# A change to a kernel

A Trainium2 kernel in Tile for eight cores. Each change is traced through the code before it is run; then its result is given, and at the end why.

## The inputs

From the reference program:

~~~python
kernel_name = 'mk_sandwich_d1_jaxref_r4_922294'
~~~

The reference program's inputs, by name, type and shape, before any split over the cores:

~~~text
L0_attn_x: bfloat16 [4, 2048, 256]
L0_attn_w_q: bfloat16 [256, 256]
L0_attn_w_k: bfloat16 [256, 256]
L0_attn_w_v: bfloat16 [256, 256]
L0_attn_w_o: bfloat16 [256, 256]
L0_attn_b_o: bfloat16 [256]
L0_ffn_gate_w: bfloat16 [8, 256]
L0_ffn_gate_b: bfloat16 [8]
L0_ffn_w1: bfloat16 [8, 512, 256]
L0_ffn_b1: bfloat16 [8, 512]
L0_ffn_w3: bfloat16 [8, 512, 256]
L0_ffn_b3: bfloat16 [8, 512]
L0_ffn_w2: bfloat16 [8, 256, 256]
L0_ffn_b2: bfloat16 [8, 256]
L0_ffn_sw1: bfloat16 [512, 256]
L0_ffn_sb1: bfloat16 [512]
L0_ffn_sw3: bfloat16 [512, 256]
L0_ffn_sb3: bfloat16 [512]
L0_ffn_sw2: bfloat16 [256, 256]
L0_ffn_sb2: bfloat16 [256]
~~~

## The kernel

This version passes the check below.

~~~python
from collections import deque
import numpy as np
import concourse.bass as bass
import concourse.tile as tile
from concourse import mybir
from concourse.kernels.custom_comms.mesh import tile_mesh_allgather_device
F32 = mybir.dt.float32
BF = mybir.dt.bfloat16
I32 = mybir.dt.int32
AF = mybir.ActivationFunctionType
OP = mybir.AluOpType
AX = mybir.AxisListType
D = 256
S = 2048
NQ = 1024
NE = 8
BIG = 3.0e38
ALL = [list(range(8))]
def input_shard_spec():
    e = ("core_a", "core_b", "hbm")
    return {
        "L0_attn_x": (("core_a", "core_b"), None, None),
        "L0_ffn_w1": (e, None, None),
        "L0_ffn_w3": (e, None, None),
        "L0_ffn_w2": (e, None, None),
        "L0_ffn_sw1": (e, None),
        "L0_ffn_sw3": (e, None),
        "L0_ffn_sw2": (e, None),
        "L0_ffn_b1": (e, None),
        "L0_ffn_b3": (e, None),
        "L0_ffn_sb1": (e,),
        "L0_ffn_sb3": (e,),
    }
def _key_tok(kt, c):
    p = np.arange(128)
    i = 64 * kt + (p % 64)
    return 2 * i + np.where(p < 64, c, 1 - c)
def _masks():
    m = np.zeros((2, 128, 192), np.float32)
    for c in range(2):
        k = _key_tok(2, c)[:, None]
        t = 2 * (128 + np.arange(64))[None, :] + c
        m[c, :, 0:64] = np.where(k <= t, BIG, 0.0)
        k = _key_tok(1, c)[:, None]
        t = 2 * np.arange(128)[None, :] + c
        m[c, :, 64:192] = np.where((k <= t) | ((k < 196) & (t < 196)), BIG, 0.0)
    return m
def _consts():
    c = np.zeros((128, 257), np.float32)
    c[:, 0:128] = np.eye(128)
    for j in range(4):
        c[32 * j + 16, 128 + 32 * j:128 + 32 * j + 32] = 1.0
        c[32 * j + 16, 256] = 1.0
    return c
def kernel(tc, ins, outs):
    nc = tc.nc
    nc_v, nc_s, nc_t, nc_g = nc.vector, nc.scalar, nc.tensor, nc.gpsimd
    x_in = ins["L0_attn_x"]
    out = outs[0]
    pid = nc.partition_id()
    par = pid % 2
    opar = 1 - par
    mask_d = nc.inline_tensor(_masks(), name="mask_c")
    const_d = nc.inline_tensor(_consts(), name="const_c")
    with tc.sbuf_pool(name="w", bufs=1) as wp, tc.sbuf_pool(name="mo", bufs=2) as mp, \
            tc.psum_pool(name="sc", bufs=2) as scp, tc.psum_pool(name="hp", bufs=2) as hp, \
            tc.psum_pool(name="yp", bufs=1) as yp, tc.psum_pool(name="vp", bufs=1) as vp, \
            tc.sbuf_pool(name="pp", bufs=10) as ppool:
        tmpc = tc.sbuf_pool(name="tmp", bufs=1)
        tp = tmpc.__enter__()
        xk = wp.tile([128, 16, D], BF, name="xk")
        xv = x_in[0].rearrange("(k i two) d -> two i k d", i=64, two=2)
        def load_x(a):
            nc.sync.dma_start(xk[0:64, a:a + 4, :], xv[bass.ds(par, 1), :, a:a + 4, :].rearrange("o i k d -> (o i) k d"))
            nc.sync.dma_start(xk[64:128, a:a + 4, :], xv[bass.ds(opar, 1), :, a:a + 4, :].rearrange("o i k d -> (o i) k d"))
        cst = wp.tile([128, 257], BF, name="cst")
        nc_g.dma_start(cst[:], const_d[:, :])
        load_x(0)
        wn = tp.tile([128, 4, 2, D], BF, name="wn")
        for n, k in enumerate(("w_q", "w_k", "w_v", "w_o")):
            nc.scalar.dma_start(wn[:, n], ins["L0_attn_" + k].rearrange("(a p) d -> p a d", p=128))
        en = tp.tile([128, 2, 4, D], BF, name="en")
        bcol = tp.tile([128, 2, 4, 1], BF, name="bcol")
        e2 = tp.tile([128, 2, D], BF, name="e2")
        sn = tp.tile([64, 2, D], BF, name="sn")
        scol = tp.tile([64, 2, 1], BF, name="scol")
        s2 = tp.tile([32, D], BF, name="s2")
        for n in range(2):
            k = ("1", "3")[n]
            ev_ = ins["L0_ffn_w" + k][0].rearrange("(a p two) d -> two p a d", p=128, two=2)
            bv_ = ins["L0_ffn_b" + k][0].rearrange("(a p two) -> two p a", p=128, two=2)
            sv = ins["L0_ffn_sw" + k].rearrange("(p two) d -> two p d", two=2)
            sb_ = ins["L0_ffn_sb" + k].rearrange("(p two) -> two p", two=2)
            for q in range(2):
                nc.scalar.dma_start(en[:, n, 2 * q:2 * q + 2], ev_[q])
                nc.sync.dma_start(bcol[:, n, 2 * q:2 * q + 2], bv_[q][:, :, None])
                nc.scalar.dma_start(sn[32 * q:32 * q + 32, n], sv[q])
                nc.sync.dma_start(scol[32 * q:32 * q + 32, n], sb_[q][:, None])
        nc.scalar.dma_start(e2[:], ins["L0_ffn_w2"][0].rearrange("(a p) f -> p a f", p=128))
        nc.scalar.dma_start(s2[:], ins["L0_ffn_sw2"][:, :])
        for a in range(4, 16, 4):
            load_x(a)
        xo = wp.tile([128, 8, D], BF, name="xo")
        xq = x_in[0].rearrange("(k i two) d -> two i k d", i=128, two=2)
        nc.sync.dma_start(xo[:], xq[bass.ds(par, 1)].rearrange("o i k d -> (o i) k d"))
        kone = wp.tile([128, 1], F32, name="kone")
        nc_v.tensor_copy(kone[:], cst[:, 256:257])
        msk = wp.tile([128, 192], BF, name="msk")
        nc_g.dma_start(msk[:], mask_d[bass.ds(par, 1), :, :].rearrange("o p f -> (o p) f"))
        ident = cst[:, 0:128]
        sel = cst[:, 128:256]
        gn = tp.tile([8, D], BF, name="gn")
        nc_g.dma_start(gn[:], ins["L0_ffn_gate_w"][:, :])
        gb = wp.tile([128, 8], F32, name="gb")
        nc_g.dma_start(gb[:], ins["L0_ffn_gate_b"][None, :].to_broadcast([128, 8]))
        b2n = wp.tile([9, D], BF, name="b2n")
        nc_g.dma_start(b2n[0:8], ins["L0_ffn_b2"][:, :])
        nc_g.dma_start(b2n[8:9], ins["L0_ffn_sb2"][None, :])
        def hb(shape, dt, name):
            return hp.tile(shape, dt, name=name, tag="h")
        def big(shape, dt, name):
            return scp.tile(shape, dt, name=name, tag="sc")
        ev = [0]
        def evac(o, i, bias=None):
            ev[0] += 1
            if ev[0] % 2 == 0:
                if bias is None:
                    nc_s.copy(o, i)
                else:
                    nc_s.activation(o, i, AF.Identity, bias=bias)
            else:
                if bias is None:
                    nc_v.tensor_copy(o, i)
                else:
                    nc_v.tensor_scalar(o, i, bias, None, OP.add)
        def rstd(v, n, tagp):
            ve = mp.tile([128, n], F32, name=tagp + "ve")
            y = mp.tile([128, n], F32, name=tagp + "y")
            t = mp.tile([128, n], F32, name=tagp + "t")
            nc_v.tensor_scalar(ve[:], v, 1e-5, None, OP.add)
            nc_v.tensor_scalar(y[:].bitcast(I32), ve[:].bitcast(I32), 1, None, OP.logical_shift_right)
            nc_v.tensor_scalar(y[:].bitcast(I32), y[:].bitcast(I32), -1.0, 1597463007.0, OP.mult, OP.add)
            for _ in range(3):
                nc_v.scalar_tensor_tensor(t[:], y[:], -0.5, y[:], OP.mult, OP.mult)
                nc_v.tensor_tensor(t[:], t[:], ve[:], OP.mult)
                nc_v.scalar_tensor_tensor(y[:], t[:], 1.5, y[:], OP.add, OP.mult)
            return y
        def stats(srcs, tagp):
            n = len(srcs)
            bs = mp.tile([128, n, 6], F32, name=tagp + "bs")
            mv = mp.tile([128, n, 2], F32, name=tagp + "mv")
            for i, s_ in enumerate(srcs):
                nc_v.bn_stats(bs[:, i, :], s_)
                nc_v.bn_aggr(mv[:, i, :], bs[:, i, :])
            return mv, rstd(mv[:, :, 1], n, tagp)
        wqk = wp.tile([128, 2, 2, 512], BF, name="wqk")
        nc_g.memset(wqk[:], 0.0)
        wv = wp.tile([128, 2, D], BF, name="wv")
        wo = wp.tile([128, 4, D], BF, name="wo")
        won = tp.tile([128, 2, 16, 32], BF, name="won")
        nc_g.memset(won[:], 0.0)
        KT = wp.tile([128, 4, S], BF, name="KT")
        QT = wp.tile([128, 4, NQ], BF, name="QT")
        V = wp.tile([128, 16, 16, 32], BF, name="V")
        nc_g.memset(V[:, :, :, 16:32], 0.0)
        nc_g.memset(V[:, :, :, 16:17], 1.0)
        def prep_attn():
            for n in (1, 0, 2):
                ps = big([128, 2, 2, 128], BF, "wtp")
                for dk in range(2):
                    for a in range(2):
                        nc_t.transpose(ps[:, dk, a, :], wn[:, n, a, 128 * dk:128 * dk + 128], ident)
                if n < 2:
                    for dk in range(2):
                        evac(wqk[:, n, dk].rearrange("p (h m) -> p h m", m=32)[:, :, 0:16],
                             ps[:, dk].rearrange("p a (h m) -> p (a h) m", m=16))
                else:
                    evac(wv[:].rearrange("p a f -> p (a f)"), ps[:].rearrange("p k a f -> p (k a f)"))
        def prep_wo():
            nc_v.tensor_copy(won[:, :, :, 0:16], wn[:, 3].rearrange("p a (h m) -> p a h m", m=16))
            for b in range(2):
                ps = hb([128, 2, 2, 128], BF, "wtp2")
                for g in range(2):
                    for a in range(2):
                        nc_t.transpose(ps[:, g, a, :], won[:, a].rearrange("p h m -> p (h m)")[:, 128 * (2 * b + g):128 * (2 * b + g) + 128], ident)
                evac(wo[:, 2 * b:2 * b + 2].rearrange("p g o -> p (g o)"), ps[:].rearrange("p g a o -> p (g a o)"))
            nc.sync.dma_start(wo[16:17, 0, :], ins["L0_attn_b_o"][None, :])
        def stage(a):
            ps_ = big if a == 0 else hb
            mv, rs = stats([xk[:, 4 * a + i, :] for i in range(4)], "l1")
            yield
            xl = mp.tile([128, 4, D], BF, name="xl")
            for i in range(4):
                eng = nc_v if a == 0 or i % 2 else nc_g
                eng.tensor_scalar(xl[:, i], xk[:, 4 * a + i], mv[:, i, 0:1], rs[:, i:i + 1], OP.subtract, OP.mult)
            yield
            xT = mp.tile([128, 2, 512], BF, name="xT")
            ps = ps_([128, 2, 4, 128], BF, "xtp")
            for i in range(4):
                for dk in range(2):
                    nc_t.transpose(ps[:, dk, i, :], xl[:, i, 128 * dk:128 * dk + 128], ident)
            for dk in range(2):
                evac(xT[:, dk], ps[:, dk].rearrange("p u f -> p (u f)"))
            yield
            c0 = 512 * a
            xq_ = [xT[:, dk].rearrange("p (k f) -> p k f", f=128)[:, :, 0:64] for dk in range(2)]
            for g in range(4):
                ps = ps_([128, 512], F32, "kps")
                for dk in range(2):
                    nc_t.matmul(ps[:], wqk[:, 1, dk, 128 * g:128 * g + 128], xT[:, dk], start=dk == 0, stop=dk == 1)
                evac(KT[:, g, c0:c0 + 512], ps[:], kone[:, 0:1])
                if g % 2:
                    yield
            for g in range(0, 4, 2):
                ps = ps_([128, 2, 256], F32, "qps")
                for w in range(2):
                    for dk in range(2):
                        nc_t.matmul(ps[:, w], wqk[:, 0, dk, 128 * (g + w):128 * (g + w) + 128], xq_[dk], start=dk == 0, stop=dk == 1)
                evac(QT[:, g:g + 2, 256 * a:256 * a + 256], ps[:])
            yield
            for u in range(0, 4, 2):
                ps = ps_([128, 2, D], F32, "vps")
                for w in range(2):
                    for dk in range(2):
                        nc_t.matmul(ps[:, w], xT[:, dk, 128 * (u + w):128 * (u + w) + 128], wv[:, dk], start=dk == 0, stop=dk == 1)
                evac(V[:, 4 * a + u:4 * a + u + 2, :, 0:16], ps[:].rearrange("p w (h m) -> p w h m", m=16))
            yield
        WC = 2880
        mine = tp.tile([128, WC], BF, name="mine")
        wall = wp.tile([128, 8, WC], BF, name="wall")
        wsh = wp.tile([128, 2, 2, 2, 256], BF, name="wsh")
        gT = wp.tile([128, 2, 8], BF, name="gT")
        def prep_experts():
            ec0 = tp.tile([128, 2, 4], F32, name="ec0")
            nc_v.tensor_copy(ec0[:], en[:, :, :, 0])
            for n in range(2):
                for t in range(4):
                    nc_v.tensor_scalar(en[:, n, t], en[:, n, t], ec0[:, n, t:t + 1], None, OP.subtract)
            nc_v.tensor_copy(en[:, :, :, 0:1], bcol[:])
            sc0 = tp.tile([64, 2], F32, name="sc0")
            nc_v.tensor_copy(sc0[:], sn[:, :, 0])
            for n in range(2):
                nc_v.tensor_scalar(sn[:, n], sn[:, n], sc0[:, n:n + 1], None, OP.subtract)
            nc_v.tensor_copy(sn[:, :, 0:1], scol[:])
            for n in range(2):
                for dk in range(2):
                    ps = hb([128, 4, 128], BF, "etp")
                    for t in range(4):
                        nc_t.transpose(ps[:, t], en[:, n, t, 128 * dk:128 * dk + 128], ident)
                    evac(mine[:, 1024 * n + 512 * dk:1024 * n + 512 * dk + 512], ps[:].rearrange("p t f -> p (t f)"))
            ps = hb([128, 2, 2, 128], BF, "etp2")
            for fk in range(2):
                for a in range(2):
                    nc_t.transpose(ps[:, fk, a], e2[:, a, 128 * fk:128 * fk + 128], ident)
            evac(mine[:, 2048:2560], ps[:].rearrange("p k a f -> p (k a f)"))
            ps = hb([128, 320], BF, "etp3")
            for n in range(2):
                for dk in range(2):
                    o_ = 128 * n + 64 * dk
                    nc_t.transpose(ps[:, o_:o_ + 64], sn[:, n, 128 * dk:128 * dk + 128], ident[0:64, 0:64])
            for fk in range(2):
                nc_t.transpose(ps[:, 256 + 32 * fk:256 + 32 * fk + 32], s2[:, 128 * fk:128 * fk + 128], ident[0:32, 0:32])
            evac(mine[:, 2560:2880], ps[:])
            tile_mesh_allgather_device(tc, wall[:], mine[:], "R p f -> S p R f", replica_groups=ALL)
        def prep_rest():
            ps = hb([128, 2, 8], BF, "gtp")
            for dk in range(2):
                nc_t.transpose(ps[:, dk], gn[:, 128 * dk:128 * dk + 128], ident[0:8, 0:8])
            nc_v.tensor_copy(gT[:], ps[:])
            for n in range(2):
                for dk in range(2):
                    for q in range(2):
                        o_ = 2560 + 128 * n + 64 * dk + 32 * q
                        nc_g.tensor_copy(wsh[:, n, dk, q].rearrange("p (r f) -> p r f", f=32), wall[:, :, o_:o_ + 32])
        def w13(e, n, dk, par_, half):
            if e < 8:
                o_ = 1024 * n + 512 * dk + 256 * par_ + 128 * half
                return wall[:, e, o_:o_ + 128]
            return wsh[:, n, dk, par_, 128 * half:128 * half + 128]
        def w2(e, fk):
            if e < 8:
                return wall[:, e, 2048 + 256 * fk:2048 + 256 * fk + 256]
            return wall[:, :, 2816 + 32 * fk:2816 + 32 * fk + 32]
        outt = wp.tile([128, 8, D], BF, name="outt")
        cw_d = nc.dram_tensor("cw_d", [4, 8, 256], BF)
        def ffn(c, ctx):
            q0, nq, T = 256 * c, 256, 2
            tail = c == 3
            at = hb([128, T, D], F32, "at")
            for t in range(T):
                for hg in range(4):
                    nc_t.matmul(at[:, t], ctx[hg][:, 128 * t:128 * t + 128], wo[:, hg], start=hg == 0, stop=hg == 3)
            mv, rs = stats([at[:, t] for t in range(T)], "l2")
            x1 = mp.tile([128, T, D], F32, name="x1")
            for t in range(T):
                nc_v.tensor_scalar(x1[:, t], at[:, t], mv[:, t, 0:1], rs[:, t:t + 1], OP.subtract, OP.mult)
            yield
            (nc_v if tail else nc_g).tensor_tensor(x1[:], x1[:], xo[:, q0 // 128:q0 // 128 + T], OP.add)
            yield
            mv, rs = stats([x1[:, t] for t in range(T)], "l3")
            xt = mp.tile([128, T, D], BF, name="xt")
            for t in range(T):
                (nc_v if tail else nc_g).tensor_scalar(xt[:, t], x1[:, t], mv[:, t, 0:1], rs[:, t:t + 1], OP.subtract, OP.mult)
            yield
            xtT = mp.tile([128, 2, nq], BF, name="xtT")
            ps = hb([128, 2, T, 128], BF, "xtps")
            for t in range(T):
                for dk in range(2):
                    nc_t.transpose(ps[:, dk, t], xt[:, t, 128 * dk:128 * dk + 128], ident)
            nc_v.tensor_copy(xtT[:].rearrange("p k f -> p (k f)"), ps[:].rearrange("p k t f -> p (k t f)"))
            yield
            lg = hb([128, T, 8], F32, "lg")
            for t in range(T):
                for dk in range(2):
                    nc_t.matmul(lg[:, t], xtT[:, dk, 128 * t:128 * t + 128], gT[:, dk], start=dk == 0, stop=dk == 1)
            nc_v.memset(xtT[0:1, 0, :], 1.0)
            mx = mp.tile([128, T, 1], F32, name="mx")
            pr = mp.tile([128, T, 8], F32, name="pr")
            bi = mp.tile([128, T, 8], F32, name="bi")
            m8 = mp.tile([128, T, 8], F32, name="m8")
            su = mp.tile([128, T, 1], F32, name="su")
            cwb = mp.tile([128, T, 9], BF, name="cwb")
            nc_g.memset(cwb[:, :, 8:9], 1.0)
            nc_v.tensor_reduce(out=mx[:, :, 0], in_=lg[:], axis=AX.X, op=OP.max)
            nc_v.tensor_tensor(pr[:], lg[:], mx[:].to_broadcast([128, T, 8]), OP.subtract)
            nc_s.activation(pr[:], pr[:], AF.Exp)
            nc_v.tensor_reduce(out=su[:, :, 0], in_=pr[:], axis=AX.X, op=OP.add)
            nc_v.reciprocal(su[:], su[:])
            nc_v.tensor_tensor(pr[:], pr[:], su[:].to_broadcast([128, T, 8]), OP.mult)
            nc_v.tensor_tensor(bi[:], pr[:], gb[:, None, :].to_broadcast([128, T, 8]), OP.add)
            for t in range(T):
                nc_v.max(m8[:, t], bi[:, t])
            nc_v.tensor_tensor(bi[:], bi[:], m8[:, :, 1:2].to_broadcast([128, T, 8]), OP.is_ge)
            nc_v.tensor_tensor(cwb[:, :, 0:8], bi[:], pr[:], OP.mult)
            yield
            cwT = mp.tile([9, nq], BF, name="cwT")
            ps = hb([9, T, 128], BF, "cwt")
            for t in range(T):
                nc_t.transpose(ps[:, t], cwb[:, t], ident)
            nc_v.tensor_copy(cwT[:], ps[:].rearrange("p t f -> p (t f)"))
            cwB = mp.tile([128, 8, nq], BF, name="cwB")
            nc.sync.dma_start(cw_d[c], cwT[0:8, :])
            nc.sync.dma_start(cwB[:], cw_d[c:c + 1].to_broadcast([128, 8, nq]))
            yield
            y = yp.tile([128, T, D], F32, name="y", tag="y")
            for t in range(T):
                nc_t.matmul(y[:, t], cwT[:, 128 * t:128 * t + 128], b2n[:], start=t == 0, stop=False)
            def down(e, a_, last):
                for t in range(T):
                    for fk in range(2):
                        nc_t.matmul(y[:, t], a_[:, fk, 128 * t:128 * t + 128], w2(e, fk), start=False, stop=last and fk == 1 and t == 1)
            prev = None
            for e in (8, 0, 1, 2, 3, 4, 5, 6, 7):
                pe = mp.tile([128, 2, 2, nq], BF, name="pe")
                for half in range(2):
                    h3 = hb([128, 2, nq], F32, "h3")
                    for q in range(2):
                        for dk in range(2):
                            nc_t.matmul(h3[:, q], w13(e, 1, dk, q, half), xtT[:, dk], start=dk == 0, stop=dk == 1)
                    h1 = hb([128, 2, nq], F32, "h1")
                    for q in range(2):
                        for dk in range(2):
                            nc_t.matmul(h1[:, q], w13(e, 0, dk, q, half), xtT[:, dk], start=dk == 0, stop=dk == 1)
                    hs = mp.tile([128, 2, nq], BF, name="hs")
                    nc_s.copy(hs[:], h3[:])
                    nc_v.tensor_tensor(pe[:, :, half], h1[:], hs[:], OP.mult)
                    if half == 0 and prev is not None:
                        down(*prev, False)
                    if half == 0:
                        yield
                nc_v.tensor_scalar(pe[:], pe[:], 7.0, None, OP.min)
                th = mp.tile([128, 2, nq], BF, name="th")
                nc_s.activation(th[:], pe[:, 0], AF.Tanh, scale=0.851)
                nc_v.tensor_scalar(pe[:, 1], pe[:, 1], -7.0, 1.0, OP.max, OP.add)
                nc_g.tensor_tensor(pe[:, 0], pe[:, 0], pe[:, 1], OP.mult)
                if e < 8:
                    nc_v.tensor_scalar(th[:], th[:], 1.0, 0.5, OP.add, OP.mult)
                    nc_g.tensor_tensor(th[:], th[:], cwB[:, e:e + 1, :].to_broadcast([128, 2, nq]), OP.mult)
                else:
                    nc_v.tensor_scalar(th[:], th[:], 1.0, 0.5, OP.add, OP.mult)
                aa = mp.tile([128, 2, nq], BF, name="aa")
                nc_v.tensor_tensor(aa[:], th[:], pe[:, 0], OP.mult)
                prev = (e, aa)
                yield
            down(*prev, True)
            mv, rs = stats([y[:, t] for t in range(T)], "l4")
            ln = mp.tile([128, T, D], F32, name="ln")
            for t in range(T):
                nc_v.tensor_scalar(ln[:, t], y[:, t], mv[:, t, 0:1], rs[:, t:t + 1], OP.subtract, OP.mult)
            (nc_v if tail else nc_g).tensor_tensor(outt[:, q0 // 128:q0 // 128 + T], ln[:], x1[:], OP.add)
            yield
        FFN_STEPS = 6 + 18 + 1
        slots = []
        for c in range(4):
            slots.append((c, None, [(hg, 4 * c + 2, 128, 128, 128 * hg) for hg in range(4)]))
            if c == 0:
                slots.append((c, None, [(hg, 3, 192, 64, 64 * hg) for hg in range(4)]))
            for hg in range(4):
                for k in range(2 * c):
                    slots.append((c, hg, [(hg, 2 * k, 0, 256, 0), (hg, 2 * k + 1, 0, 256, 256)]))
                if c == 0:
                    slots.append((c, hg, [(hg, 0, 0, 256, 0), (hg, 1, 0, 256, 256)]))
                else:
                    slots.append((c, hg, [(hg, 4 * c, 0, 256, 256), (hg, 4 * c + 3, 192, 64, 0), (hg, 4 * c + 1, 64, 192, 64)]))
        def mtt(ap, m):
            nc_v.tensor_tensor(ap, ap, m, OP.min)
        def mask(P, c, hg, blocks):
            if hg is None:
                w_ = blocks[0][3]
                for b in range(2):
                    v = P[:, b, 0:4 * w_].rearrange("p (g f) -> p g f", f=w_)[:, :, 0:64]
                    mtt(v, msk[:, None, 0:64].to_broadcast([128, 4, 64]))
            elif c == 0:
                mtt(P[:, :, 256:384], msk[:, None, 64:192].to_broadcast([128, 2, 128]))
            elif blocks[0][1] == 4 * c:
                mtt(P[:, :, 256:320], msk[:, None, 0:64].to_broadcast([128, 2, 64]))
                mtt(P[:, 0, 0:128].rearrange("p (g f) -> p g f", f=64), msk[:, None, 0:64].to_broadcast([128, 2, 64]))
                mtt(P[:, 1, 0:128].rearrange("p (g f) -> p g f", f=64), msk[:, None, 0:64].to_broadcast([128, 2, 64]))
        pvt = [None]
        ctxs = {}
        edge = {}
        def pv(c, hg, blocks, Ps):
            todo = [(b_, Ps) for b_ in blocks]
            first = blocks[0][1] == 0
            last = c == 0 or blocks[0][1] == 4 * c
            if first:
                pvt[0] = vp.tile([128, 2, 256], F32, name="pv", tag="pv")
            if last:
                todo += [(b_, P_) for b_, P_ in edge[c] if b_[0] == hg]
            t = pvt[0]
            for n, ((_, kt, lo, w_, off), P_) in enumerate(todo):
                for j in range(4):
                    nc_t.matmul(t[32 * j:32 * j + 32, 0, lo:256], V[:, kt, 4 * hg + j, :], P_[j // 2][:, j % 2, off:off + w_],
                                start=kt == 0, stop=last and n == len(todo) - 1)
            if last:
                cs = mp.tile([128, 256], BF, name="cs")
                nc_v.tensor_copy(cs[:], t[:, 0])
                nc_t.matmul(t[:, 1], sel, cs[:], start=True, stop=True)
                rc = mp.tile([128, 256], F32, name="rc")
                nc_v.reciprocal(rc[:], t[:, 1])
                cn = mp.tile([128, 256], BF, name=f"cn{hg}")
                (nc_v if c == 3 and hg == 3 else nc_g).tensor_tensor(cn[:], cs[:], rc[:], OP.mult)
                ctxs.setdefault(c, []).append(cn)
                if hg == 3:
                    bgq.append(ffn(c, ctxs[c]))
        bgq = deque()
        def bg(n):
            while n > 0 and bgq:
                if next(bgq[0], StopIteration) is StopIteration:
                    bgq.popleft()
                else:
                    n -= 1
        prep_attn()
        s0 = stage(0)
        next(s0)
        next(s0)
        next(s0)
        prep_experts()
        for _ in s0:
            pass
        prep_wo()
        pend = []
        st = None
        nper = {c: sum(1 for s_ in slots if s_[0] == c) for c in range(4)}
        credit, cur = 0.0, -1
        rate = FFN_STEPS * 3 / (nper[1] + nper[2] + nper[3])
        for c, hg, blocks in slots:
            if c != cur:
                cur = c
                if st is not None:
                    for _ in st:
                        pass
                    st = None
                if c < 3:
                    st = stage(c + 1)
                    qrate = 7.0 / (nper[c] - 2)
                    qcredit = 0.0
                if c == 1:
                    prep_rest()
            Ps = []
            wid = sum(b_[3] for b_ in blocks)
            for h2 in range(2):
                sc = big([128, 2, 512], F32, "sc")
                P = ppool.tile([128, 2, 512], BF, name="P" if hg is not None else "PL", bufs=8 if hg is not None else 4)
                Ps.append(P)
                for g, kt, lo, w_, off in blocks:
                    for b in range(2):
                        j = 2 * h2 + b
                        nc_t.matmul(sc[:, b, off:off + w_], KT[32 * j:32 * j + 32, g, 128 * kt:128 * kt + 128],
                                    QT[32 * j:32 * j + 32, g, 256 * c + lo:256 * c + 256], start=True, stop=True)
                nc_s.activation(P[:, :, 0:wid], sc[:, :, 0:wid], AF.Exp, scale=0.25)
                mask(P, c, hg, blocks)
            if hg is None:
                edge.setdefault(c, []).extend((b_, Ps) for b_ in blocks)
            else:
                pend.append((c, hg, blocks, Ps))
            if len(pend) >= 3:
                for p_ in pend[:2]:
                    pv(*p_)
                pend = pend[2:]
            qcredit += qrate
            while qcredit >= 1 and st is not None:
                qcredit -= 1
                if next(st, StopIteration) is StopIteration:
                    st = None
            if c > 0:
                credit += rate
                k = int(credit)
                credit -= k
                bg(k)
        for p_ in pend:
            pv(*p_)
        bg(1000)
        od = nc.dram_tensor("od", [128, 8 * D], BF)
        ga = nc.dram_tensor("ga", [8, 128, 8 * D], BF)
        nc.sync.dma_start(od[:, :], outt[:].rearrange("p k d -> p (k d)"))
        tile_mesh_allgather_device(tc, ga[:, :, :], od[:, :], replica_groups=ALL)
        with tc.If(pid == 0):
            for r in range(8):
                ov = out[r // 2].rearrange("(k p two) d -> two p k d", p=128, two=2)[r % 2]
                (nc.sync if r % 2 == 0 else nc.scalar).dma_start(ov, ga[r].rearrange("p (k d) -> p k d", d=D))
        tmpc.__exit__(None, None, None)
~~~

## The check

Each version is built for the chip and then run in the instruction-level simulator with its race detector on. The run must end, and the outputs must be finite and agree with the reference within bounds. A version can fail by a data race, a semaphore race, a deadlock, NaN or inf, wrong values, a read of memory that it has not written, or a refusal by the build. The simulator fills memory that was never written with NaN and refuses most reads of bytes that still belong to an earlier tile. Tile gives a tile its slot at its first write; tiles of one tag take their slots in the order in which the code first writes them, while other ready work may be reordered; a deadlock over slots is found when the kernel is built.

## Change 1, to the kernel above

~~~diff
--- before.py
+++ after.py
@@ -286,6 +286,8 @@
         def ffn(c, ctx):
             q0, nq, T = 256 * c, 256, 2
             tail = c == 3
+            if not tail:
+                yield
             at = hb([128, T, D], F32, "at")
             for t in range(T):
                 for hg in range(4):
@@ -351,20 +353,23 @@
                         nc_t.matmul(y[:, t], a_[:, fk, 128 * t:128 * t + 128], w2(e, fk), start=False, stop=last and fk == 1 and t == 1)
             prev = None
             for e in (8, 0, 1, 2, 3, 4, 5, 6, 7):
-                pe = mp.tile([128, 2, 2, nq], BF, name="pe")
+                pe = mp.tile([128, 2, 2, nq], BF, name="pe", bufs=3)
                 for half in range(2):
-                    h3 = hb([128, 2, nq], F32, "h3")
+                    if tail and (e + half) % 3 != 0:
+                        hh = big([128, 2, 2, nq], F32, "hh")
+                        h3, h1 = hh[:, 0], hh[:, 1]
+                    else:
+                        h3, h1 = hb([128, 2, nq], F32, "h3")[:], hb([128, 2, nq], F32, "h1")[:]
                     for q in range(2):
                         for dk in range(2):
                             nc_t.matmul(h3[:, q], w13(e, 1, dk, q, half), xtT[:, dk], start=dk == 0, stop=dk == 1)
-                    h1 = hb([128, 2, nq], F32, "h1")
                     for q in range(2):
                         for dk in range(2):
                             nc_t.matmul(h1[:, q], w13(e, 0, dk, q, half), xtT[:, dk], start=dk == 0, stop=dk == 1)
                     hs = mp.tile([128, 2, nq], BF, name="hs")
-                    nc_s.copy(hs[:], h3[:])
-                    nc_v.tensor_tensor(pe[:, :, half], h1[:], hs[:], OP.mult)
-                    if half == 0 and prev is not None:
+                    nc_s.copy(hs[:], h3)
+                    nc_v.tensor_tensor(pe[:, :, half], h1, hs[:], OP.mult)
+                    if half == 1 and prev is not None:
                         down(*prev, False)
                     if half == 0:
                         yield
@@ -378,9 +383,11 @@
                     nc_g.tensor_tensor(th[:], th[:], cwB[:, e:e + 1, :].to_broadcast([128, 2, nq]), OP.mult)
                 else:
                     nc_v.tensor_scalar(th[:], th[:], 1.0, 0.5, OP.add, OP.mult)
-                aa = mp.tile([128, 2, nq], BF, name="aa")
+                aa = mp.tile([128, 2, nq], BF, name="aa", bufs=3)
                 nc_v.tensor_tensor(aa[:], th[:], pe[:, 0], OP.mult)
                 prev = (e, aa)
+                yield
+            if not tail:
                 yield
             down(*prev, True)
             mv, rs = stats([y[:, t] for t in range(T)], "l4")
@@ -389,7 +396,7 @@
                 nc_v.tensor_scalar(ln[:, t], y[:, t], mv[:, t, 0:1], rs[:, t:t + 1], OP.subtract, OP.mult)
             (nc_v if tail else nc_g).tensor_tensor(outt[:, q0 // 128:q0 // 128 + T], ln[:], x1[:], OP.add)
             yield
-        FFN_STEPS = 6 + 18 + 1
+        FFN_STEPS = 7 + 18 + 2
         slots = []
         for c in range(4):
             slots.append((c, None, [(hg, 4 * c + 2, 128, 128, 128 * hg) for hg in range(4)]))
@@ -424,20 +431,26 @@
             first = blocks[0][1] == 0
             last = c == 0 or blocks[0][1] == 4 * c
             if first:
-                pvt[0] = vp.tile([128, 2, 256], F32, name="pv", tag="pv")
+                pvt[0] = vp.tile([128, 256], F32, name="pv", tag="pv")
             if last:
                 todo += [(b_, P_) for b_, P_ in edge[c] if b_[0] == hg]
             t = pvt[0]
             for n, ((_, kt, lo, w_, off), P_) in enumerate(todo):
                 for j in range(4):
-                    nc_t.matmul(t[32 * j:32 * j + 32, 0, lo:256], V[:, kt, 4 * hg + j, :], P_[j // 2][:, j % 2, off:off + w_],
+                    nc_t.matmul(t[32 * j:32 * j + 32, lo:256], V[:, kt, 4 * hg + j, :], P_[j // 2][:, j % 2, off:off + w_],
                                 start=kt == 0, stop=last and n == len(todo) - 1)
             if last:
                 cs = mp.tile([128, 256], BF, name="cs")
-                nc_v.tensor_copy(cs[:], t[:, 0])
-                nc_t.matmul(t[:, 1], sel, cs[:], start=True, stop=True)
+                nc_v.tensor_copy(cs[:], t[:])
+                late.append((c, hg, cs))
+        late = []
+        def norm():
+            while late:
+                c, hg, cs = late.pop(0)
+                sb = hb([128, 256], F32, "sb")
+                nc_t.matmul(sb[:], sel, cs[:], start=True, stop=True)
                 rc = mp.tile([128, 256], F32, name="rc")
-                nc_v.reciprocal(rc[:], t[:, 1])
+                nc_v.reciprocal(rc[:], sb[:])
                 cn = mp.tile([128, 256], BF, name=f"cn{hg}")
                 (nc_v if c == 3 and hg == 3 else nc_g).tensor_tensor(cn[:], cs[:], rc[:], OP.mult)
                 ctxs.setdefault(c, []).append(cn)
@@ -459,6 +472,8 @@
         for _ in s0:
             pass
         prep_wo()
+        man = tc.manual_schedule(engines={mybir.EngineType.PE})
+        man.__enter__()
         pend = []
         st = None
         nper = {c: sum(1 for s_ in slots if s_[0] == c) for c in range(4)}
@@ -494,10 +509,9 @@
                 edge.setdefault(c, []).extend((b_, Ps) for b_ in blocks)
             else:
                 pend.append((c, hg, blocks, Ps))
+            norm()
             if len(pend) >= 3:
-                for p_ in pend[:2]:
-                    pv(*p_)
-                pend = pend[2:]
+                pv(*pend.pop(0))
             qcredit += qrate
             while qcredit >= 1 and st is not None:
                 qcredit -= 1
@@ -509,8 +523,11 @@
                 credit -= k
                 bg(k)
         for p_ in pend:
+            norm()
             pv(*p_)
+        norm()
         bg(1000)
+        man.__exit__(None, None, None)
         od = nc.dram_tensor("od", [128, 8 * D], BF)
         ga = nc.dram_tensor("ga", [8, 128, 8 * D], BF)
         nc.sync.dma_start(od[:, :], outt[:].rearrange("p k d -> p (k d)"))
~~~

### Trace

1. The diff, hunk by hunk.
 - `ffn` head: non-tail chunks yield once before `at`.
 - Expert loop: `pe` gets bufs=3; for `tail` and `(e + half) % 3 != 0`, h3/h1 become halves of `hh`, tag "sc"; otherwise two "h" tiles. `down(*prev, False)` moves to half 1.
 - `aa` gets bufs=3; a yield is added before the final `down` for non-tail chunks.
 - `FFN_STEPS` goes from 25 to 27.
 - `pv`: the tile shrinks to [128, 256]; the `sel` product moves to `norm()`, into an "h" tile `sb`, through the list `late`.
 - `tc.manual_schedule(engines={mybir.EngineType.PE})` encloses the slot loop up to `bg(1000)`.
 - Loop: `norm()` comes before the pop, and one `pv` is popped where two were; the tail loop calls `norm()` too.

2. PSUM space. "sc" tiles are 2*512*4 = 4096 bytes, 2 banks, two slots: 4 banks. `hh` is 2*2*256*4 = 4096 bytes, the same. "h" has 2 banks, y 1, pv 1 (1024 bytes padded to a bank). The total stays at 8. `hh[:, 0]` fills one 2 KiB bank and `hh[:, 1]` the next, so each matmul output stays within one bank.

3. SBUF growth. `pe` has 2*2*256*2 = 2048 bytes and gains one slot; `aa` has 1024 bytes and gains one. That is 3 KiB per partition, a small growth.

4. Does h1/h3 indexing still hold? `h3[:, q]` on `hh[:, 0]` gives [128, 256], and `nc_s.copy(hs[:], h3)` takes [128, 2, 256]. Shapes agree on both branches. For e=8, half=0 the remainder is 2, so `hh` is used; for e=8, half=1 it is 0, so "h" is used. The tail generator is queued only after the c=3, hg=3 normalisation, hence `hh` tiles follow every score tile in tag order.

5. Does moving `down` break a lifetime? At e=0, half=1, `down(8, aa)` reads the first `aa`; at e=7, half=1 it reads e=6's; the final call reads e=7's. `aa` has three slots and at most two are awaiting a `down`. The accumulation in `y` starts with `start=t == 0` in the bias matmul, and every `down` passes start=False, so its group is unchanged.

6. Does `norm` consume what was written? `cs` is filled by `nc_v.tensor_copy(cs[:], t[:])` before the append, and `late` is drained at the following slot. At most one entry waits, so two `cs` slots suffice. `late = []` is executed before the first call of `pv`. `ctxs[c]` is appended in hg order, and `ffn` is queued after all four. `sb` is read by `reciprocal` at once, so it holds no "h" slot across later matrix work.

7. The new order on TensorE. The context names PE, so its instructions keep the order in which the code emits them; the Trainium skill's PSUM page also states that matmuls start and complete in program order once issued. The question is whether some PE instruction then waits on a reader whose release lies further down the same stream. The tags followed here are "P" (8), "PL" (4) and "sc" (2).

8. Run c=0. `slots` gives edge slot (0, None, kt=2), edge slot (0, None, kt=3), then hg=0, 1, 2, 3. The two edge slots write PL tiles 1-2 and 3-4, filling all four "PL" slots. `edge[0]` holds blocks of every hg against those tiles. For c=0, `last = c == 0 or ...` is true for each hg, so each of the four `pv` calls reads them: `todo += [(b_, P_) for b_, P_ in edge[c] if b_[0] == hg]`. PL tiles 1 and 2 are therefore released only after `pv(0, hg=3)`.

9. `pend` during c=0. After hg=0 length 1; hg=1 length 2; hg=2 length 3, `pv(*pend.pop(0))` emits hg=0; hg=3 length 3, emits hg=1. Left: [hg=2, hg=3]. "P" tiles number 8, which fit its 8 slots.

10. Enter c=1. The stage is drained and `prep_rest` runs; neither calls `pv`. The edge slot (1, None, kt=6) comes first. h2=0: `sc` tile A is filled, then `nc_s.activation(P[...], sc[...], AF.Exp, scale=0.25)` wants PL tile 5, which needs PL tile 1's slot. That is released by `pv(0, hg=3)`, not yet emitted. h2=1: `sc` tile B is filled, and its exponential wants PL tile 6, which needs tile 2's slot, with the same condition. An edge slot goes to `edge`, not `pend`; `len(pend)` is 2, so no `pv` is emitted here. `norm()` emits hg=1's `sel` matmul only.

11. Next slot (1, hg=0, k=0). `big(...)` asks for tile C of tag "sc" with bufs=2; A and B are both held, since the exponentials that read them are held up. C's first writer is a score matmul, next on PE apart from stage work. `pv(0, hg=2)` comes at this slot's end and `pv(0, hg=3)` one slot later, both behind C's matmuls in PE order.

12. Can anything break the ring? ScalarE may reorder its own ready work, but no other reader frees A or B. `pv(0, hg=3)` has its operands ready, yet the PE order places it after C. The ring is: C waits for A's exponential; that waits for PL tile 1's slot; that waits for `pv(0, hg=3)`; that waits behind C. Before the change the PE order was free, so the two ready `pv` calls could move ahead of C. A release of PL by an earlier reader is excluded, because step 8 shows hg=3 reading both tiles.

13. Later chunks. c=1 and c=2 use two PL tiles each, so at the c=2 edge slot two slots would already be free after c=0. The ring is specific to the c=0 to c=1 boundary, where `if c == 0` adds the second edge slot.

14. Weighing. The tail tiles, `norm`, the moved `down` and space close. The slot ring of steps 10 to 12 does not depend on timing: it follows from 4 "PL" slots, 2 "sc" slots and a fixed PE stream. The forecast is a deadlock over slots, found at build. The one remaining doubt is the exact meaning of `manual_schedule`, whose body is not printed.

Verdict before the run: it deadlocks (chance of passing: 10 in 100).

### Result

The version deadlocked.

~~~text
concourse.bass_interp.DeadlockException: Deadlock detected!
Tile cwb_3219 (needed by I-3220, InstMemset from kernel.py::325) is waiting for a slot of tag 'cwb' (without tag= or offset=, a tile's tag is its name) of pool 'mo' (bufs=2); all of that tag's slots are held by cwb_2154, cwb_989.
Tile PL_628 (needed by I-637, InstActivation from kernel.py::506) is waiting for a slot of tag 'PL' (without tag= or offset=, a tile's tag is its name) of pool 'pp' (bufs=4); all of that tag's slots are held by PL_374, PL_387, PL_425, PL_438.
Tile sc_659 (needed by I-661, InstMatmult from kernel.py::504) is waiting for a slot of tag 'sc' (without tag= or offset=, a tile's tag is its name) of pool 'sc' (bufs=2); all of that tag's slots are held by sc_627, sc_640.
If the tiles on a line above must be live at the same time, raise bufs= for their tag or give some of them another tag.
Core 0, ins I-638, InstTensorTensor from kernel.py::413 deadlocked waiting for instruction I-637, InstActivation from kernel.py::506 to complete in instruction I-638
Core 0, ins I-639, InstTensorTensor from kernel.py::413 deadlocked waiting for instruction I-637, InstActivation from kernel.py::506 to complete in instruction I-639
Core 0, ins I-650, InstActivation from kernel.py::506 deadlocked waiting for instruction I-637, InstActivation from kernel.py::506 to start in instruction I-650
Core 0, ins I-662, InstMatmult from kernel.py::504 deadlocked waiting for instruction I-661, InstMatmult from kernel.py::504 to start in instruction I-662
Core 0, ins I-663, InstMatmult from kernel.py::504 deadlocked waiting for instruction I-661, InstMatmult from kernel.py::504 to start in instruction I-663
Core 0, ins I-663, InstMatmult from kernel.py::504 deadlocked waiting for instruction I-6
~~~

## Trying a fix

Steps 8 to 12 found this ring: PL_628 is tile 5, its four holders tiles 1 to 4, sc_627 and sc_640 are A and B, sc_659 is C. The repair must emit pv(0, hg=2) and pv(0, hg=3) before the c=1 edge slot; draining pend there adds no SBUF.

~~~diff
--- before.py
+++ after.py
@@ -492,4 +492,8 @@
                     qcredit = 0.0
                 if c == 1:
+                    for p_ in pend:
+                        norm()
+                        pv(*p_)
+                    pend = []
                     prep_rest()
             Ps = []
~~~

All four c=0 pv calls now precede PL tile 5 on TensorE, so tiles 1 to 4 can be released. Later edges hold at most four PL tiles, P at most six of eight, and late one cs. Other tags release in code order before reuse. The remaining risks are SBUF, which by count is nearly full but untouched by the patch, and a fault of the change that the deadlock hid. Chance of passing: 85 in 100.

The patched version passed the check.

The run confirms that draining `pend` at `if c == 1:` removes the ring and that no second fault was behind it; the version was not run on a chip. The patch cures the fault and keeps the rest of the change. It gives up the deferral of two `pv` calls past the c=1 edge scores. "The repair must emit" is too strong in its place: only C and what follows it on TensorE are blocked, so by the code the two `pv` calls could also come after the c=1 edge scores and before C. Six `PL` slots would break the ring too, but they need 4096 more bytes per partition, and the tiles in the printed code leave at most about 1 KiB of the roughly 208 KiB usable. The placement of the two `pv` calls after the c=1 edge scores and before C was not run.

## Why change 1 failed

Under a fixed TensorE order, a slot's last reader on TensorE has to be emitted before any matmul that cannot start until that slot is reused. The rule comes from `tc.manual_schedule(engines={mybir.EngineType.PE})`, whose body is not printed; the deadlock shows that ready `pv` matmuls did not pass a stalled score matmul. The old loop also left hg=2 and hg=3 pending with four `PL` slots, and free TensorE ordering protected it.

On a chip. The build stops while the instructions are being ordered, so no program exists and nothing reaches a chip.

The trace in hindsight. The forecast was right, and steps 8 to 12 decided it. The content of `pend` comes from the code; the message prints the held slots and the blocked score matmul. Its `cwb` line follows from the same ring: the third `cwb` tile waits for the first, whose transposes stand behind C on TensorE, and the patch leaves `cwb` as it was. Recounting gives 4 + 2 `PL` tiles against 4 slots. Step 7 rested on the name `manual_schedule`, as step 14 admitted; the deadlock settles that doubt. The patched version keeps four `PL` slots and passes, because the first four tiles lose their last reader before the next two are asked for.

To carry over. When a change fixes one engine's instruction order, recheck each tag wherever the code writes a new tile of it, chunk boundaries above all: count the new tile and the tiles still awaiting a reader that the code emits later on that engine, or a reader elsewhere that waits, directly or through other engines, for work emitted later on that engine, against the tag's slots. An excess deadlocks when an instruction ahead of that reader, or of that later work, on the engine waits, directly or through other engines, for the new tile.
